# A change to a kernel

A Trainium2 kernel in raw Bass. Each change is traced through the code before it is run; then its result is given, and at the end why.

## The inputs

From the reference program:

~~~python
kernel_name = 'mk_gnn_preln_d1_gnn_r8_ca77dd'
_drawn_inputs = setup_inputs
def setup_inputs(seed: int=0):
    np.random.seed(seed)
    _w = jnp.asarray
    def _rec_inputs():
        import jax
        import jax.numpy as jnp
        _gk = jax.random.key(seed)
        x = -0.000202 + 1 * jax.random.normal(jax.random.fold_in(_gk, 1), (6250, 128), jnp.float32)
        src = jax.random.randint(jax.random.fold_in(_gk, 2), (200000,), 0, 6250, jnp.int32)
        dst = jnp.minimum((6250 * jax.random.uniform(jax.random.fold_in(_gk, 3), (200000,)) ** 2.0).astype(jnp.int32), 49999)
        _o = jnp.argsort(dst, stable=True)
        src = src[_o]
        dst = dst[_o]
        edge_attr_20 = jax.random.uniform(jax.random.fold_in(_gk, 11), (200000, 20), jnp.float32, 0.0, 1)
        edge_weight1 = jax.random.uniform(jax.random.fold_in(_gk, 13), (200000, 1), jnp.float32, 0.0, 1)
        return (x, src, dst, edge_attr_20, edge_weight1)
    x, src, dst, edge_attr_20, edge_weight1 = _rec_inputs()
    def _L0_gnn_setup():
        import jax, jax.numpy as jnp
        import numpy as np
        N_ATOMS = 6250
        N_PAIRS = 200000
        F = 128
        NF = 128
        RBF = 20
        LOG2 = float(np.log(2.0))
        def shifted_softplus(x):
            return jax.nn.softplus(x) - LOG2
        key = jax.random.key(seed)
        ks = jax.random.split(key, 12)
        inv = lambda n: 1.0 / np.sqrt(n)
        return {'atomic_embedding': jax.random.normal(ks[0], (N_ATOMS, F), jnp.float32), 'pair_indices': jax.random.randint(ks[1], (2, N_PAIRS), 0, N_ATOMS, jnp.int32), 'f_ij': jax.random.uniform(ks[2], (N_PAIRS, RBF), jnp.float32), 'f_ij_cutoff': jax.random.uniform(ks[3], (N_PAIRS, 1), jnp.float32), 'W_in': jax.random.normal(ks[4], (F, NF), jnp.float32) * inv(F), 'W_f1': jax.random.normal(ks[5], (RBF, NF), jnp.float32) * inv(RBF), 'b_f1': jnp.zeros((NF,), jnp.float32), 'W_f2': jax.random.normal(ks[6], (NF, NF), jnp.float32) * inv(NF), 'b_f2': jnp.zeros((NF,), jnp.float32), 'W_o1': jax.random.normal(ks[7], (NF, F), jnp.float32) * inv(NF), 'b_o1': jnp.zeros((F,), jnp.float32), 'W_o2': jax.random.normal(ks[8], (F, F), jnp.float32) * inv(F), 'b_o2': jnp.zeros((F,), jnp.float32)}
    _L0_gnn_all = _L0_gnn_setup()
    _L0_gnn_in = {k: v for k, v in _L0_gnn_all.items() if k in ('W_in', 'W_f1', 'b_f1', 'W_f2', 'b_f2', 'W_o1', 'b_o1', 'W_o2', 'b_o2')}
    del _L0_gnn_all
    return {'x': x, 'src': src, 'dst': dst, 'edge_attr_20': edge_attr_20, 'edge_weight1': edge_weight1, 'L0_gnn_W_in': _L0_gnn_in['W_in'], 'L0_gnn_W_f1': _L0_gnn_in['W_f1'], 'L0_gnn_b_f1': _L0_gnn_in['b_f1'], 'L0_gnn_W_f2': _L0_gnn_in['W_f2'], 'L0_gnn_b_f2': _L0_gnn_in['b_f2'], 'L0_gnn_W_o1': _L0_gnn_in['W_o1'], 'L0_gnn_b_o1': _L0_gnn_in['b_o1'], 'L0_gnn_W_o2': _L0_gnn_in['W_o2'], 'L0_gnn_b_o2': _L0_gnn_in['b_o2']}
def setup_inputs(seed=0):
    import zlib
    import numpy as np
    out = dict(_drawn_inputs(seed))
    spreads = {'L0_gnn_b_f1': (0.0, 0.1),
     'L0_gnn_b_f2': (0.0, 0.1),
     'L0_gnn_b_o1': (0.0, 0.1),
     'L0_gnn_b_o2': (0.0, 0.1)}
    factors = {}
    for name, (base, spread) in spreads.items():
        noise = np.random.default_rng([zlib.crc32(name.encode()), seed]).standard_normal(out[name].shape)
        drawn = base * np.exp(spread * noise) if base else spread * noise
        out[name] = jnp.asarray(drawn.astype(out[name].dtype))
    for name, factor in factors.items():
        out[name] = (out[name] * factor).astype(out[name].dtype)
    return out
~~~

## The kernel

This version passes the check below. Parts that the changes do not touch are left out, as marked.

~~~python
from contextlib import ExitStack
import math
import concourse.bass as bass
from concourse import mybir
P = 128
T = 4
CE = P * T
W = 42
KW = 3 * W
U = 16
ON_PE = (3, 7, 11, 15)
BINS = 16
CAP = 64
FIRST_PEELED = 2
SLOTS = 4
FW = P + 1
def gnn_kernel(nc, x, src, src_cols, dst, dst_cols, attr_cols, cutoff_cols, W_in, W_f1, b_f1, W_f2, b_f2, W_o1, b_o1, W_o2, b_o2, out):
    fp32, bf16, fp16, i32, i16 = (mybir.dt.float32, mybir.dt.bfloat16, mybir.dt.float16, mybir.dt.int32, mybir.dt.int16)
    ALU, ACT, AX = mybir.AluOpType, mybir.ActivationFunctionType, mybir.AxisListType
    N, F = x.shape
    NCH, HALVES, RBF, HALF = attr_cols.shape
    assert HALVES == 2 and HALF == CE // 2 and RBF <= 32 and F == P
    G = -(-NCH // P)
    rows_of = [min(P, NCH - g * P) for g in range(G)]
    NB = -(-N // P)
    NLAST = N - (NB - 1) * P
    NQ = -(-NB // 4)
    EB = 3
    NPC = -(-NB // EB)
    assert NLAST == P or (NB % 4 == 1 and NB % EB == 1)
    ACC_ROWS = -(-(N + P) // (10 * P)) * 10 * P
    LN2 = math.log(2.0)
    NU = NCH // U
    NPE = NU * len(ON_PE)
    NL = NB * P // BINS
    JT = BINS * CAP // P
    PC = 3 * F + 2
    NQU = len(ON_PE)
    assert NU >= FIRST_PEELED + 2 and NL <= 512 and NPE % 4 == 0 and NQU % SLOTS == 0 and JT == 2 * SLOTS and F == P
    acc = [nc.dram_tensor(f"acc{t}", (ACC_ROWS, F), fp32, kind="Internal").ap() for t in range(T)]
    xw_parts = nc.dram_tensor("xw_parts", (3, N, F), fp32, kind="Internal").ap()
    src_rows = nc.dram_tensor("src_rows", (NCH, CE), i16, kind="Internal").ap()
    dst_rows = nc.dram_tensor("dst_rows", (NCH, CE), bf16, kind="Internal").ap()
    ctx = ExitStack()
    with ctx:
        def sb(name, shape, dt=fp32):
            return ctx.enter_context(nc.sbuf_tensor(name, shape, dt))
        def sem(name):
            return ctx.enter_context(nc.semaphore(name))
        def high_half(words):
            return words.bitcast(bf16).rearrange("p (n two) -> p n two", two=2)[:, :, 1]
        ident = sb("ident", [P, P])
        ones = sb("ones", [P, P])
        ones_bf = sb("ones_bf", [P, P], bf16)
        column_no = sb("column_no", [P, P])
        row_no = sb("row_no", [P, 1])
        is_row = sb("is_row", [P, 3])
        weight = sb("weight", [P, 1])
        weight_limit = sb("weight_limit", [P, 1])
        weight_bits = sb("weight_bits", [P, 1], i32)
        later_bf = sb("later_bf", [P, P], bf16)
        counting = sb("counting", [P, BINS * CAP], fp16)
        spare_row = sb("spare_row", [P, 1])
        w_in = sb("w_in", [P, F])
        w_f1 = sb("w_f1", [64 + RBF, F])
        w_f2 = sb("w_f2", [P, F])
        w_o1 = sb("w_o1", [P, F])
        w_o2 = sb("w_o2", [P, F])
        bf1 = sb("bf1", [P, 1])
        bf1_negative = sb("bf1_negative", [P, 1])
        bf1_less_ln2 = sb("bf1_less_ln2", [P, P])
        bo1 = sb("bo1", [P, 1])
        bo1_negative = sb("bo1_negative", [P, 1])
        bo1_less_ln2 = sb("bo1_less_ln2", [P, P])
        bf2_row = sb("bf2_row", [P, F])
        bo2_row = sb("bo2_row", [P, F])
        bf2_hi = sb("bf2_hi", [P, F], bf16)
        bf2_mid = sb("bf2_mid", [P, F], bf16)
        bf2_rest = sb("bf2_rest", [P, F])
        bf2_sum = sb("bf2_sum", [P, F])
        bf2_parts = sb("bf2_parts", [P, T, F], bf16)
        stats = sb("stats", [P, NB, 6])
        meanvar = sb("meanvar", [P, NB, 2])
        std = sb("std", [P, NB])
        rstd = sb("rstd", [P, NB])
        region1 = sb("region1", [P, max(3 * G * CE, BINS * NL)])
        src_int = region1[:, 0:NCH * T].bitcast(i32).rearrange("p (c t) -> p c t", t=T)
        dst_f = region1[:, G * CE:2 * G * CE].rearrange("p (g e) -> p g e", g=G)
        accT = region1[:, 0:BINS * NL].rearrange("p (b l) -> p b l", b=BINS)
        pe_src, local_i, bit_i = (region1[:, 2 * G * CE + k * NPE * T:2 * G * CE + (k + 1) * NPE * T].bitcast(i32).rearrange("p (n t) -> p n t", t=T) for k in range(3))
        bin_f = region1[:, 2 * G * CE + 3 * NPE * T:2 * G * CE + 4 * NPE * T].rearrange("p (n t) -> p n t", t=T)
        assert 4 * NPE * T <= G * CE
        region2 = sb("region2", [P, max(NB * F, 4 * T * EB * F, 14 * CE + 6 * T)])
# ... lines 94 to 114 left out
        ZB = 10
        assert ACC_ROWS // P % ZB == 0
        NZ = ACC_ROWS // P // ZB
# ... lines 118 to 133 left out
        widest = sb("widest", [1, 2])
        narrow = sb("narrow", [1, 1])
        in_order = sb("in_order", [1, 1], i32)
        digits = sb("digits", [P, NPE, T, 2])
        rank = sb("rank", [P, T, NPE])
        place_col = sb("place_col", [P, NPE, T])
        rank_max = sb("rank_max", [P, 1])
        attrT = sb("attrT", [64 + RBF, 4, CE // 2])
        dst_b = sb("dst_b", [P, 4, CE], bf16)
        src_b = sb("src_b", [P, 4, CE], i16)
        xwin = sb("xwin", [P, 4, F])
        dst_now = sb("dst_now", [P, 4, T], i32)
        onehot = sb("onehot", [P, 2, CE], bf16)
        moved = sb("moved", [P, 4, T])
        target = sb("target", [P, 4, T], i32)
        ps_all = ctx.enter_context(nc.psum_tensor("ps", [P, 8, 512], fp32))
        ps = [ps_all[:, i, :] for i in range(8)]
        hidden_ps = ps_all[:, 4:6, 0:CE // 2]
        sums_ps = [ps[0][:, t * FW:(t + 1) * FW] for t in range(T - 1)] + [ps[5][:, CE // 2:CE // 2 + FW]]
        binned_ps = ps[1]
        s_xs = [sem(f"x_loaded{k}") for k in range(4)]
        s_w = sem("weights_loaded")
        s_chunks = [sem("src_loaded"), sem("dst_loaded")]
        s_cols = sem("src_columns_loaded")
        s_cut = sem("cutoff_columns_loaded")
        s_iota = sem("iota_done")
        s_const = sem("constants_ready")
        s_zero = sem("zeros_ready")
        s_accz = sem("accumulators_cleared")
        s_var = sem("variance_ready")
        s_std = sem("std_ready")
        s_chain = sem("dve_chain")
        s_norm = sem("normed_ready")
        s_tr = sem("hT_in_psum")
        s_hT = sem("hT_ready")
        s_xw = sem("xw_in_psum")
        s_part = [sem(f"xw_part{k}_ready") for k in range(3)]
        s_parts = [sem("xw_parts_stored_even"), sem("xw_parts_stored_odd")]
        s_shift = sem("bo1_less_ln2_ready")
        s_bias = sem("bias_sums_in_psum")
        s_biasr = sem("bias_rows_ready")
        s_src16 = sem("src_rows_16_ready")
        s_rel = sem("dst_rows_relative_ready")
        s_rows = sem("chunk_rows_stored")
        s_chf = sem("chunk_rows_float_ready")
        s_col = sem("columns_ready")
        s_diag = sem("diagonals_ready")
        s_bps = sem("bases_in_psum")
        s_base = sem("bases_ready")
        s_inbin = sem("bins_ready")
        s_rkps = sem("ranks_in_psum")
        s_rank = sem("ranks_ready")
        s_rmax = sem("rank_maxima_ready")
        s_rmps = sem("rank_maxima_in_psum")
        s_flag = sem("order_flag_ready")
        s_attr = [sem(f"attr_loaded{k}") for k in range(4)]
        s_dstb = [sem(f"dst_rows_loaded{k}") for k in range(4)]
        s_srcb = [sem(f"src_rows_loaded{k}") for k in range(4)]
        s_xwin = [sem(f"window_loaded{k}") for k in range(4)]
        s_dnow = [sem(f"dst_now_loaded{k}") for k in range(4)]
        s_gath = [sem(f"rows_gathered{k}") for k in range(4)]
        s_scat = [sem(f"scattered{t}") for t in range(T)]
        s_last_sum = sem("last_sums_ready")
        s_hp = sem("hidden_in_psum")
        s_size = sem("hidden_size_ready")
        s_exp = sem("hidden_exp_ready")
        s_log = sem("hidden_log_ready")
        s_h = sem("hidden_ready")
        s_oh = sem("onehot_ready")
        s_same = sem("same_ready")
        s_wcol = sem("message_weights_ready")
        s_last = sem("last_x_reloaded")
        s_go = sem("pool_may_go")
        s_sp_go = sem("sync_may_go")
        s_moved = sem("moved_ready")
        s_idx = sem("targets_ready")
        s_xgp = sem("xg_in_psum")
        s_xg = sem("xg_ready")
        s_fp = sem("filter_in_psum")
        s_msg = sem("message_ready")
        s_sp = sem("sums_in_psum")
        s_s = sem("sums_ready")
        s_place = sem("places_ready")
        s_mid = sem("payload_middle_ready")
        s_pay = sem("payload_ready")
        s_binps = sem("binned_in_psum")
        s_binned = sem("binned_ready")
        s_node = sem("in_node_ready")
        s_dense = sem("node_sums_in_psum")
        s_accT = sem("node_sums_added")
        s_accz_T = sem("node_sums_cleared")
        s_ald = [sem(f"acc_loaded{k}") for k in range(4)]
        s_add01 = sem("acc_0_1_added")
        s_add23 = sem("acc_2_3_added")
        s_add = sem("acc_added")
        s_tp = sem("totalT_in_psum")
        s_t = sem("totalT_ready")
        s_o1 = sem("out_hidden_in_psum")
        s_so = sem("out_size_ready")
        s_eo = sem("out_exp_ready")
        s_lo1 = sem("out_log_ready")
        s_o1s = sem("out_hidden_ready")
        s_o2 = sem("out_in_psum")
        s_o = sem("out_ready")
        s_ost = [sem("out_stored_even"), sem("out_stored_odd")]
        s_res = sem("residual_ready")
        def quad(q):
            b = range(4 * q, min(4 * q + 4, NB))
            return b, (NLAST if b[-1] == NB - 1 and NLAST < P else P)
        def piece(q):
            return range(EB * q, min(EB * q + EB, NB))
        def stores_until(q_end, h):
            return len(range(h, q_end, 2))
        x_pieces = [range(k * NB // 4, (k + 1) * NB // 4) for k in range(4)]
        quads_stored = [len(range(h, NQ, 2)) for h in range(2)]
        def halves(columns):
            return columns.rearrange("p (r c) -> p r c", r=2)
        def known(c):
            return type(c) is int
        def on_pe(u, k):
            return k % U in ON_PE and (not known(u) or 0 <= u * U + k < NU * U)
        def exists(u, k):
            return not known(u) or 0 <= u * U + k < NCH
        def pool_chunk(u, k):
            return exists(u, k) and not on_pe(u, k)
        def pe_until(u, k):
            if known(u):
                return sum(1 for c in range(min(u * U + k + 1, NU * U)) if c % U in ON_PE)
            q, r = divmod(k, U)
            return (u + q) * len(ON_PE) + sum(1 for n in ON_PE if n <= r)
        def pool_until(u, k):
            if known(u):
                return max(0, min(u * U + k + 1, NCH)) - pe_until(u, k)
            q, r = divmod(k, U)
            return (u + q) * (U - len(ON_PE)) + (r + 1 - sum(1 for n in ON_PE if n <= r))
        def wait(eng, semaphore, value):
            if CUR[0] and value <= 0:
                raise RuntimeError("NONPOSITIVE " + str(value))
            if not known(value) or value > 0:
                eng.wait_ge(semaphore, value)
        def after(eng, semaphore, u, k):
            wait(eng, semaphore, u * U + k + 1)
        def after_slot(eng, semaphores, u, k, dmas=1):
            if not known(u) or u * U + k >= 0:
                wait(eng, semaphores[k % 4], (u * (U // 4) + k // 4 + 1) * 16 * dmas)
        def src_rows_until(u, k):
            if known(u):
                return sum(1 for c in range(k % 4, u * U + k + 1, 4) if c % U not in ON_PE or c >= NU * U)
            q, r = divmod(k, U)
            ours = [n for n in range(k % 4, U, 4) if n not in ON_PE]
            return (u + q) * len(ours) + sum(1 for n in ours if n <= r)
        BINNED_AT = {4: (0,), 5: (1, 2), 6: (3, 4), 7: (5, 6), 8: (7,)}
        NODES_AT = ((5, 0, (3, 2)), (6, 0, (1, 0)), (7, 1, (3, 2)), (8, 1, (1, 0)))
        DENSE_AT = ((7, 0), (9, 1))
        ADDED_AT = ((8, 0), (10, 1))
        LAST_DENSE = NU * U - U + ON_PE[-1] + DENSE_AT[-1][0]
        EXTRA = 2 * (SLOTS - 1)
        def tile_of(kk_slot, i):
            return (2 * kk_slot + i) % JT
        def binnings(u, k):
            jobs = []
            for off in sorted(BINNED_AT, reverse=True):
                if (k - off) % U in ON_PE and on_pe(u, k - off):
                    jobs += [(pe_until(u, k - off) - 1, ON_PE.index((k - off) % U) % SLOTS, i) for i in BINNED_AT[off]]
            return jobs
        def dense_jobs(u, k, table, lag):
            jobs = []
            for off, i, *more in sorted(table, reverse=True):
                if (k - off) % U in ON_PE and on_pe(u, k - off):
                    jobs.append((pe_until(u, k - off) - 1, ON_PE.index((k - off) % U) % SLOTS, i, *more))
            if known(u):
                e = u * U + k - LAST_DENSE - 1 - lag
                if 0 <= e < EXTRA:
                    jobs.append((NPE + e // 2, e // 2, e % 2, *[(3, 2, 1, 0) for _ in table[0][2:]]))
            return jobs
        def holds(kk, d):
            return not known(kk) or 0 <= kk - d < NPE
        def nodes_until(kk, i):
            if known(kk):
                return sum(sum(1 for d in range(SLOTS) if holds(q, d)) * (2 if q < kk else i + 1) for q in range(kk + 1))
            return kk * (2 * SLOTS) + SLOTS * (i + 1) - SLOTS * (SLOTS - 1)
        def hybrid_steps(eng, step):
            for k in (-2, -1):
                step(0, k)
            for u in range(FIRST_PEELED):
                for k in range(U):
                    step(u, k)
            CUR[0] = 1
            for k in range(U):
                step(FIRST_PEELED, k)
            CUR[0] = 0
            for turn in range(1, NU - FIRST_PEELED - 1):
                for k in range(U):
                    step(turn + FIRST_PEELED, k)
            for c in range((NU - 1) * U, max(NCH + 2, LAST_DENSE + EXTRA + 3)):
                step(c // U, c % U)
        def general_steps(eng, step):
            turns = (NCH - 2 - 6) // 4
            for i in range(-2, 6):
                step(i, i % 4)
            with eng.Fori(0, turns) as turn:
                for j in range(4):
                    step(turn * 4 + (6 + j), (6 + j) % 4)
            for i in range(6 + turns * 4, NCH + 2):
                step(i, i % 4)
        def there(c):
            return not known(c) or 0 <= c < NCH
        def past(eng, semaphore, c, per=1):
            if not known(c) or c >= 0:
                eng.wait_ge(semaphore, c * per + per)
        def past_slot(eng, semaphores, c, slot, dmas=1):
            if not known(c) or c >= 0:
                eng.wait_ge(semaphores[slot], (c - slot) * (4 * dmas) + 16 * dmas)
        def both(eng, value_of, hybrid, general):
            eng.wait_ge(s_flag, 1)
            flag = value_of()
            with eng.If(flag == 1):
                hybrid()
            with eng.Else():
                general()
        CUR = [0]
        block = ctx.enter_context(nc.Block())
        @block.sync
        def _(sp):
            def load_nodes(k):
                b = x_pieces[k]
                whole = b if b[-1] < NB - 1 or NLAST == P else b[:-1]
                sp.dma_start(xs[:, whole[0]:whole[-1] + 1, :],
                             x[whole[0] * P:(whole[-1] + 1) * P, :].rearrange("(b p) f -> p b f", p=P)).then_inc(s_xs[k], 16)
                if len(whole) < len(b):
                    sp.dma_start(xs[0:NLAST, NB - 1, :], x[(NB - 1) * P:N, :]).then_inc(s_xs[k], 16)
            def load_chunks(k):
                tile = chunk_i[:, k]
                for g in range(G):
                    r = rows_of[g]
                    sp.dma_start(tile[0:r, g, :], (src, dst)[k][g * P:g * P + r, :]).then_inc(s_chunks[k], 16)
# ... lines 370 to 379 left out
            def clear(t, k):
                sp.dma_start(acc[t].rearrange("(k p r) f -> k p (r f)", p=P, r=ZB)[k], zeros).then_inc(s_accz, 16)
# ... lines 382 to 384 left out
            def store_rows(semaphore, a, tile):
                for g in range(G):
                    sp.wait_ge(semaphore, g + 1)
                    sp.dma_start(a[g * P:g * P + rows_of[g], :], tile[0:rows_of[g], g, :]).then_inc(s_rows, 16)
# ... lines 389 to 408 left out
            def after_parts():
                for h in range(2):
                    sp.wait_ge(s_parts[h], 16 * 3 * quads_stored[h])
            def load_attr(c, slot):
                for r in range(2):
                    sp.dma_start(attrT[64 * r:64 * r + RBF, slot, :],
                                 attr_cols[bass.ds(c, 1), r, :, :].rearrange("o k e -> k (o e)")).then_inc(s_attr[slot], 16)
            def reload_nodes():
                whole = NB if NLAST == P else NB - 1
                sp.dma_start(xs[:, 0:whole, :], x[0:whole * P, :].rearrange("(b p) f -> p b f", p=P)).then_inc(s_last, 16)
                if NLAST < P:
                    sp.dma_start(xs[0:NLAST, NB - 1, :], x[(NB - 1) * P:N, :]).then_inc(s_last, 16)
            def hybrid_loads():
                def step(u, k):
                    n, slot = k + 2, (k + 2) % 4
                    if exists(u, n):
                        c = u * U + n
                        after(sp, s_hp, u, n - 4)
                        sp.sem_inc(s_sp_go, 1)
                        load_attr(c, slot)
                        after(sp, s_oh, u, n - 4)
                        sp.sem_inc(s_sp_go, 1)
                        sp.dma_start(dst_b[:, slot, :], dst_rows[bass.ds(c, 1), :].to_broadcast([P, CE])).then_inc(s_dstb[slot], 16)
                    if pool_chunk(u, n):
                        wait(sp, s_same, pool_until(u, n - 4))
                        sp.sem_inc(s_sp_go, 1)
                        sp.dma_start(src_b[:, slot, :], src_rows[bass.ds(u * U + n, 1), :].to_broadcast([P, CE])).then_inc(s_srcb[slot], 16)
                    n, slot = k + 1, (k + 1) % 4
                    if exists(u, n):
                        base = sp.value_load(base_row[0:1, bass.ds(u * U + n, 1)], min_val=0, max_val=N - W)
                        after(sp, s_xgp, u, n - 4)
                        sp.sem_inc(s_sp_go, 1)
                        if known(u) and u * U + n == 0:
                            after_parts()
                        sp.dma_start(xwin[0:KW, slot, :], xw_parts[:, bass.ds(base, W), :]).then_inc(s_xwin[slot], 16)
# ... lines 444 to 450 left out
                def step(i, m):
                    c, slot = i + 2, (m + 2) % 4
                    if there(c):
                        past(sp, s_hp, c - 4)
                        sp.sem_inc(s_sp_go, 1)
                        load_attr(c, slot)
                        past(sp, s_same, c - 4)
                        sp.sem_inc(s_sp_go, 1)
                        sp.dma_start(src_b[:, slot, :], src_rows[bass.ds(c, 1), :].to_broadcast([P, CE])).then_inc(s_srcb[slot], 16)
                        past_slot(sp, s_gath, c - 4, slot, T)
                        sp.sem_inc(s_sp_go, 1)
                        sp.dma_start(dst_now[:, slot, :], dst_cols[:, bass.ds(c, 1), :].rearrange("p o t -> p (o t)")).then_inc(s_dnow[slot], 16)
# ... lines 463 to 494 left out
            def scatter(t, slot):
                pool.sem_inc(s_go, 1)
                nc.gpsimd.indirect_dma_start(
                    out=acc[t], out_offset=bass.IndirectOffsetOnAxis(ap=target[:, slot, t:t + 1], axis=0),
                    in_=summed[:, slot, t, 0:F], in_offset=None,
                    compute_op=ALU.add).then_inc(s_scat[t], 16)
            def hybrid_scatters():
                def step(u, k):
                    n = k - 1
                    if pool_chunk(u, n):
                        wait(pool, s_idx, pool_until(u, n))
                        wait(pool, s_s, pool_until(u, n))
                        for t in range(T):
                            wait(pool, s_scat[t], 16 * (pool_until(u, n) - 1))
                            scatter(t, n % 4)
                hybrid_steps(pool, step)
# ... lines 511 to 513 left out
                def step(i, m):
                    c, slot = i + 1, (m + 1) % 4
                    if there(c):
                        past(pool, s_xg, c - 4)
                        past_slot(pool, s_dnow, c, slot)
                        pool.sem_inc(s_go, 1)
                        for t in range(T):
                            nc.gpsimd.indirect_dma_start(
                                out=gathered[:, slot, t, :], out_offset=None, in_=xw_parts[0],
                                in_offset=bass.IndirectOffsetOnAxis(ap=dst_now[:, slot, t:t + 1], axis=0)).then_inc(s_gath[slot], 16)
                    c, slot = i - 1, (m - 1) % 4
                    if there(c):
                        past(pool, s_idx, c)
                        past(pool, s_s, c)
                        for t in range(T):
                            past(pool, s_scat[t], c - 1, 16)
                            scatter(t, slot)
# ... lines 531 to 560 left out
            def relu(q):
                blocks, last = quad(q)
                w = (len(blocks) - 1) * P + last
                act.wait_ge(s_tr, q + 1)
                if q >= 2:
                    act.wait_ge(s_xw, q - 1)
                nc.scalar.activation(hT[:, q % 2, 0:w], ps[q % 2][:, 0:w], ACT.Relu).then_inc(s_hT, 1)
# ... lines 568 to 581 left out
            def softplus(z, bias, a, steps, value):
                nc.scalar.activation(a, z, ACT.Abs, bias=bias).then_inc(steps[0], 1)
                act.wait_ge(steps[0], value)
                nc.scalar.activation(a, a, ACT.Exp, scale=-1.0).then_inc(steps[1], 1)
                act.wait_ge(steps[1], value)
                nc.scalar.activation(a, a, ACT.Ln, bias=1.0).then_inc(steps[2], 1)
            def take_sums(slot):
                nc.scalar.activation(summed[:, slot, T - 1, :], sums_ps[T - 1], ACT.Copy).then_inc(s_last_sum, 1)
                nc.scalar.activation(summed[:, slot, 0:T - 1, :].rearrange("p t c -> p (t c)"), ps[0][:, 0:(T - 1) * FW], ACT.Copy).then_inc(s_s, 1)
# ... lines 591 to 598 left out
                def step(u, k):
                    jobs = binnings(u, k)
                    n = k + 1
                    if exists(u, n):
                        after(act, s_hp, u, n)
                        after(act, s_h, u, n - 2)
                        softplus(hidden_ps, bf1[:, 0:1], halves(hidden_exp[:, n % 2, :]), (s_size, s_exp, s_log), u * U + n + 1)
                    for job in jobs[:1]:
                        take_binned(*job)
                    n = k
                    if exists(u, n):
                        after(act, s_xgp, u, n)
                        after(act, s_msg, u, n - 2)
                        for t in range(T):
                            last = nc.scalar.activation(xg[:, n % 2, t * F:(t + 1) * F], ps[3][:, t * F:(t + 1) * F], ACT.Copy,
                                                        scale=cut_col[:, bass.ds(u * U + n, 1), t])
                        last.then_inc(s_xg, 1)
                    for job in jobs[1:]:
                        take_binned(*job)
                    n = k - 1
                    if pool_chunk(u, n):
                        wait(act, s_sp, pool_until(u, n))
                        for t in range(T):
                            wait(act, s_scat[t], 16 * pool_until(u, n - 4))
                        wait(act, s_moved, pool_until(u, n - 4))
                        take_sums(n % 4)
                hybrid_steps(act, step)
            def general_evacuations():
                def step(i, m):
                    c, odd = i + 1, (m + 1) % 2
                    if there(c):
                        past(act, s_hp, c)
                        past(act, s_h, c - 2)
                        softplus(hidden_ps, bf1[:, 0:1], halves(hidden_exp[:, odd, :]), (s_size, s_exp, s_log), c + 1)
                    c, slot, odd = i, m, m % 2
                    if there(c):
                        past_slot(act, s_gath, c, slot, T)
                        past(act, s_msg, c - 2)
                        for t in range(T):
                            last = nc.scalar.activation(xg[:, odd, t * F:(t + 1) * F], gathered[:, slot, t, :], ACT.Copy,
                                                        scale=cut_col[:, bass.ds(c, 1), t])
                        last.then_inc(s_xg, 1)
                    c, slot = i - 1, (m - 1) % 4
                    if there(c):
                        past(act, s_sp, c)
                        for t in range(T):
                            past(act, s_scat[t], c - 4, 16)
                        past(act, s_moved, c - 4)
                        take_sums(slot)
# ... lines 648 to 664 left out
        def _(dve):
            chain = [0]
            def link(ins):
                chain[0] += 1
                ins.then_inc(s_chain, 1)
                dve.wait_ge(s_chain, chain[0])
            V = nc.vector
            V.memset(ones[:, :], 1.0)
            V.memset(ones_bf[:, :], 1.0)
            dve.wait_ge(s_iota, 3)
            V.tensor_scalar(ident[:, :], column_no[:, :], row_no[:, 0:1], None, ALU.is_equal)
            link(V.tensor_scalar(weight_bits[:, :], row_no[:, 0:1], -1.0, 127.0 + 63.0, ALU.mult, ALU.add))
            link(V.tensor_scalar(weight[:, :].bitcast(i32), weight_bits[:, :], 23, None, ALU.logical_shift_left))
# ... lines 678 to 683 left out
            for k in range(3):
                V.tensor_scalar(is_row[:, k:k + 1], row_no[:, 0:1], float(k), None, ALU.is_equal)
            V.tensor_scalar(spare_row[:, :], row_no[:, 0:1], float(N), None, ALU.add).then_inc(s_const, 1)
            dve.wait_ge(s_const, 1)
# ... lines 688 to 719 left out
            def normalize(q):
                for b in quad(q)[0]:
                    r = P if b < NB - 1 else NLAST
                    last = V.tensor_scalar(normed[0:r, b, :], xs[0:r, b, :], meanvar[0:r, b, 0:1], rstd[0:r, b:b + 1],
                                           ALU.subtract, ALU.mult)
                last.then_inc(s_norm, 1)
# ... lines 726 to 758 left out
            def bases():
                dve.wait_ge(s_bps, 1)
                V.tensor_copy(base_row[0:1, 0:NCH], ps[6][0:1, 0:NCH]).then_inc(s_base, 1)
                link(V.tensor_reduce(widest[0:1, 0:1], ps[7][0:1, 0:NCH], AX.X, ALU.max))
            def bins():
                dve.wait_ge(s_cols, 16)
                dve.wait_ge(s_src16, G)
                dve.wait_ge(s_iota, 3)
                for r, k in enumerate(ON_PE):
                    last = V.tensor_copy(pe_src[:, :, :].rearrange("p (u r) t -> p u r t", r=len(ON_PE))[:, :, r, :],
                                         src_int[:, 0:NU * U, :].rearrange("p (u k) t -> p u k t", k=U)[:, :, k, :])
                link(last)
                V.tensor_scalar(local_i[:, :, :], pe_src[:, :, :], 4, None, ALU.logical_shift_right)
                link(V.tensor_scalar(pe_src[:, :, :], pe_src[:, :, :], BINS - 1, None, ALU.bitwise_and))
                V.tensor_scalar(bit_i[:, :, :], local_i[:, :, :], 1, None, ALU.bitwise_and)
                link(V.tensor_copy(bin_f[:, :, :], pe_src[:, :, :]))
                V.tensor_copy(digits[:, :, :, 1], bit_i[:, :, :])
                V.tensor_tensor(digits[:, :, :, 0], local_i[:, :, :], bit_i[:, :, :], ALU.subtract)
                for t in range(T):
                    V.tensor_tensor(in_bin[:, t, :, :], bin_f[:, :, t].unsqueeze(2).to_broadcast([P, NPE, BINS]),
                                    counting[:, 0:BINS].unsqueeze(1).to_broadcast([P, NPE, BINS]), ALU.is_equal).then_inc(s_inbin, 1)
            def ranks(j):
                t, h = divmod(j, 2)
                half = slice(h * (NPE // 2), (h + 1) * (NPE // 2))
                n = NPE // 4
                counts = ps_all[:, 4:6, 0:n * BINS].rearrange("p s (n b) -> p s n b", b=BINS)
                own = in_bin[:, t, half, :].rearrange("p (s n) b -> p s n b", s=2)
                dve.wait_ge(s_rkps, j + 1)
                for s in range(2):
                    last = V.tensor_tensor(counts[:, s], counts[:, s], own[:, s], ALU.mult)
                link(last)
                V.tensor_reduce(rank[:, t, half].rearrange("p (s n) -> p s n", s=2), counts, AX.X, ALU.add).then_inc(s_rank, 1)
            def flag():
                dve.wait_ge(s_rank, 2 * T)
                V.scalar_tensor_tensor(place_col[:, :, :].rearrange("p n t -> p t n"), bin_f[:, :, :].rearrange("p n t -> p t n"), float(CAP),
                                       rank[:, :, :], ALU.mult, ALU.add)
                V.tensor_reduce(rank_max[:, :], rank[:, :, :].rearrange("p t n -> p (t n)"), AX.X, ALU.max).then_inc(s_rmax, 1)
                dve.wait_ge(s_rmps, 1)
                link(V.tensor_reduce(widest[0:1, 1:2], ps[7][0:1, 0:P], AX.X, ALU.max))
                link(V.tensor_scalar(narrow[0:1, 0:1], widest[0:1, 0:1], float(W), None, ALU.is_lt))
                V.scalar_tensor_tensor(in_order[0:1, 0:1], widest[0:1, 1:2], float(CAP), narrow[0:1, 0:1],
                                       ALU.is_lt, ALU.mult).then_inc(s_flag, 1)
            normalize(0)
            normalize(1)
            for q in range(NQ + 2):
                if q >= 2:
                    less_high(q - 2, 1)
                if q + 2 < NQ:
                    normalize(q + 2)
                if q == 2:
                    extremes(range(0, (G + 1) // 2))
                if q == 3:
                    extremes(range((G + 1) // 2, G))
                if q == 4:
                    diagonals()
                if q == 8:
                    bases()
                if 1 <= q <= NQ:
                    less_high(q - 1, 0)
            bins()
            for j in range(2 * T):
                ranks(j)
            flag()
            dve.wait_ge(s_col, 1)
            dve.wait_ge(s_tr, NQ)
            V.tensor_copy(message[:, :, :, F:FW].rearrange("p h t o -> p (h t) o"),
                          weight[:, 0:1].unsqueeze(1).to_broadcast([P, 2 * T, 1])).then_inc(s_wcol, 1)
            def duplicates(c, slot, same_half):
                V.tensor_tensor(same_half.rearrange("p (t e) -> p t e", t=T),
                                src_b[:, slot, :].rearrange("p (t e) -> p t e", t=T),
                                src_col[:, bass.ds(c, 1), :].rearrange("p o t -> p (o t)").unsqueeze(2).to_broadcast([P, T, P]),
                                ALU.is_equal).then_inc(s_same, 1)
            def move(slot):
                V.tensor_scalar(moved[:, slot, :], summed[:, slot, :, F], weight_limit[:, 0:1], spare_row[:, 0:1], ALU.is_gt, ALU.mult).then_inc(s_moved, 1)
            def aim(c, slot):
                V.tensor_tensor(target[:, slot, :], moved[:, slot, :], src_col[:, bass.ds(c, 1), :].rearrange("p o t -> p (o t)"),
                                ALU.max).then_inc(s_idx, 1)
            def combine(odd):
                V.scalar_tensor_tensor(halves(hidden[:, odd, :]), hidden_ps, bf1_negative[:, 0:1], halves(hidden_exp[:, odd, :]),
                                       ALU.max, ALU.add).then_inc(s_h, 1)
            def hybrid_work():
                def places(u, n, tiles):
                    kk = pe_until(u, n) - 1
                    h = ON_PE.index(n % U) % 2
                    if tiles[0] == 0:
                        wait(dve, s_binps, (kk - 1) * JT)
                    for t in tiles:
                        V.tensor_scalar(place[:, h, t, :], counting[:, :], place_col[:, bass.ds(kk, 1), t], None,
                                        ALU.is_equal).then_inc(s_place, 1)
                def step(u, k):
                    n = k - 2
                    if pool_chunk(u, n):
                        wait(dve, s_s, pool_until(u, n))
                        move(n % 4)
                        wait(dve, s_moved, pool_until(u, n))
                        for t in range(T):
                            wait(dve, s_scat[t], 16 * pool_until(u, n - 4))
                        aim(u * U + n, n % 4)
                    n = k + 1
                    if exists(u, n):
                        after_slot(dve, s_dstb, u, n)
                        after(dve, s_xgp, u, n - 2)
                        V.tensor_scalar(onehot[0:KW, n % 2, :], dst_b[0:KW, n % 4, :], row_in_window[0:KW, 0:1], None,
                                        ALU.is_equal).then_inc(s_oh, 1)
                        after(dve, s_log, u, n)
                        after(dve, s_fp, u, n - 1 - 1)
                        combine(n % 2)
                    for kk, h, i in dense_jobs(u, k, ADDED_AT, 1):
                        j = tile_of(h, i)
                        wait(dve, s_dense, kk * 2 + i + 1)
                        into = accT[:, 2 * j:2 * j + 2, :]
                        if known(kk) and kk < SLOTS:
                            V.tensor_copy(into, ps_all[:, 6:8, 0:NL]).then_inc(s_accT, 1)
                        else:
                            wait(dve, s_accT, (kk - SLOTS) * 2 + i + 1)
                            V.tensor_tensor(into, into, ps_all[:, 6:8, 0:NL], ALU.add).then_inc(s_accT, 1)
                    n = k
                    if pool_chunk(u, n):
                        wait(dve, s_srcb[n % 4], 16 * src_rows_until(u, n))
                        wait(dve, s_sp, pool_until(u, n - 2))
                        duplicates(u * U + n, n % 4, same[:, n % 2, :])
                    if exists(u, n):
                        after(dve, s_fp, u, n)
                        after(dve, s_xg, u, n)
                        filtered = ps[2].rearrange("p (t f) -> p t f", t=T)
                        gate = xg[:, n % 2, :].rearrange("p (t f) -> p t f", t=T)
                        if on_pe(u, n):
                            kk = pe_until(u, n) - 1
                            wait(dve, s_binps, (kk - 1) * JT)
                            V.tensor_tensor(payload[:, ON_PE.index(n % U) % 2, :, 0:F], filtered, gate, ALU.mult).then_inc(s_msg, 1)
                            places(u, n, (0, 1))
                        else:
                            V.tensor_tensor(message[:, n % 2, :, 0:F], filtered, gate, ALU.mult).then_inc(s_msg, 1)
                    n = k - 1
                    if on_pe(u, n):
                        kk = pe_until(u, n) - 1
                        h = ON_PE.index(n % U) % 2
                        whole, middle, low = (payload[:, h, :, i * F:(i + 1) * F] for i in range(3))
                        def top(i):
                            return payload_high[:, h, :, i * F:(i + 1) * F]
                        after(dve, s_msg, u, n)
                        V.tensor_copy(payload[:, h, :, 3 * F:PC], digits[:, bass.ds(kk, 1), :, :].rearrange("p o t d -> p (o t) d"))
                        V.tensor_tensor(middle, whole, top(0), ALU.subtract).then_inc(s_mid, 1)
                        wait(dve, s_mid, kk + 1)
                        V.tensor_tensor(low, middle, top(1), ALU.subtract).then_inc(s_pay, 1)
                    if on_pe(u, k - 2):
                        places(u, k - 2, (2,))
                    if on_pe(u, k - 3):
                        places(u, k - 3, (3,))
                    for kk, h, i, ages in dense_jobs(u, k, NODES_AT, 0):
                        j = tile_of(h, i)
                        wait(dve, s_dense, kk * 2 + i - 1)
                        for d in ages:
                            if holds(kk, d):
                                slot = (h - d) % SLOTS
                                wait(dve, s_binned, (kk - d) * JT + i + 2 * d + 1)
                                V.tensor_scalar(in_node[:, i, slot, :], counting[:, 0:NL], binned[:, slot, j, 3 * F:3 * F + 1],
                                                binned[:, slot, j, 3 * F + 1:PC], ALU.subtract, ALU.is_equal).then_inc(s_node, 1)
                hybrid_steps(dve, step)
                dve.wait_ge(s_accT, 2 * NPE + EXTRA)
            def general_work():
                V.memset(accT, 0.0).then_inc(s_accz_T, 1)
                dve.wait_ge(s_accz_T, 1)
                def step(i, m):
                    c, slot = i - 2, (m - 2) % 4
                    if there(c):
                        past(dve, s_s, c)
                        move(slot)
                        past(dve, s_moved, c)
                        for t in range(T):
                            past(dve, s_scat[t], c - 4, 16)
                        aim(c, slot)
                    c, odd = i + 1, (m + 1) % 2
                    if there(c):
                        past(dve, s_log, c)
                        past(dve, s_fp, c - 2)
                        combine(odd)
                    c, slot, odd = i, m, m % 2
                    if there(c):
                        past_slot(dve, s_srcb, c, slot)
                        past(dve, s_sp, c - 2)
                        duplicates(c, slot, same[:, odd, :])
                        past(dve, s_fp, c)
                        past(dve, s_xg, c)
                        V.tensor_tensor(message[:, odd, :, 0:F], ps[2].rearrange("p (t f) -> p t f", t=T),
                                        xg[:, odd, :].rearrange("p (t f) -> p t f", t=T), ALU.mult).then_inc(s_msg, 1)
# ... lines 945 to 971 left out
            def out_hidden(q):
                n, h = len(piece(q)) * P, q % 2
                dve.wait_ge(s_lo1, q + 1)
                if q >= 2:
                    dve.wait_ge(s_o2, q - 1)
                V.scalar_tensor_tensor(hid_o[:, h, 0:n], ps[4 + h][:, 0:n], bo1_negative[:, 0:1], log_o[:, h, 0:n], ALU.max, ALU.add).then_inc(s_o1s, 1)
# ... lines 978 to 989 left out
                    with_pe_part(q - 1)
                if 2 <= q < NPC + 2:
                    out_hidden(q - 2)
                if q >= 3:
                    finish(q - 3)
        @block.tensor
        def _(pe):
            MM, TR = nc.tensor.matmul, nc.tensor.transpose
            pe.wait_ge(s_const, 1)
            def tr(q):
                blocks, last = quad(q)
                pe.wait_ge(s_norm, q + 1)
                if q >= 2:
                    pe.wait_ge(s_hT, q - 1)
                for j, b in enumerate(blocks):
                    r = last if j == len(blocks) - 1 else P
                    ins = TR(ps[q % 2][:, j * P:j * P + r], normed[0:r, b, :], ident[0:r, 0:r])
                ins.then_inc(s_tr, 1)
            def product(q):
                blocks, last = quad(q)
                pe.wait_ge(s_hT, q + 1)
                if q >= 2:
                    pe.wait_ge(s_part[0], q - 1)
                for j, b in enumerate(blocks):
                    r = last if j == len(blocks) - 1 else P
                    ins = MM(ps[2 + q % 2][0:r, j * F:(j + 1) * F], hT[:, q % 2, j * P:j * P + r], w_in[:, :], start=True, stop=True)
                ins.then_inc(s_xw, 1)
            def bases():
                pe.wait_ge(s_diag, 1)
                pe.wait_ge(s_biasr, 1)
                for k in range(2):
                    for g in range(G):
                        r = rows_of[g]
                        ins = MM(ps[6 + k][:, g * P:g * P + r], ones[0:r, :], diag[0:r, g, k, 0:r], start=True, stop=True)
                ins.then_inc(s_bps, 1)
            def ranks(j):
                t, h = divmod(j, 2)
                n = NPE // 4
                pe.wait_ge(s_inbin, t + 1)
                wait(pe, s_rank, j)
                for s in range(2):
                    first = h * (NPE // 2) + s * n
                    for b in range(t + 1):
                        ins = MM(ps[4 + s][:, 0:n * BINS], ones_bf[:, :] if b < t else later_bf[:, :],
                                 in_bin[:, b, first:first + n, :].rearrange("p n b -> p (n b)"), start=(b == 0), stop=(b == t))
                ins.then_inc(s_rkps, 1)
            pe.wait_ge(s_w, 16 * 10)
            pe.wait_ge(s_shift, 1)
            MM(ps[6][:, 0:F], bf1_less_ln2[:, :], w_f2[:, :], start=True, stop=True)
            MM(ps[6][:, F:2 * F], bo1_less_ln2[:, :], w_o2[:, :], start=True, stop=True).then_inc(s_bias, 1)
            for q in range(NQ + 1):
                if q < NQ:
                    tr(q)
                if q >= 1:
                    product(q - 1)
                    if q == 7:
                        bases()
            for j in range(2 * T):
                ranks(j)
            pe.wait_ge(s_rmax, 1)
            TR(ps[7][0:1, 0:P], rank_max[:, 0:1], ident[:, :]).then_inc(s_rmps, 1)
            def hidden_product(slot):
                for r in range(2):
                    rows = slice(64 * r, 64 * r + RBF)
                    ins = MM(hidden_ps[:, r, :], w_f1[rows, :], attrT[rows, slot, :], start=True, stop=True)
                ins.then_inc(s_hp, 1)
            def filter_product(odd):
                MM(ps[2], ones_bf[:, :], bf2_parts[:, :, :].rearrange("p t f -> p (t f)"), start=True, stop=False, skip_group_check=True)
                for t in range(T):
                    ins = MM(ps[2][:, t * F:(t + 1) * F], hidden[:, odd, t * P:(t + 1) * P], w_f2[:, :],
                             start=False, stop=(t == T - 1), skip_group_check=True)
                ins.then_inc(s_fp, 1)
            def same_product(odd, tiles):
                for t in tiles:
                    ins = MM(sums_ps[t], same[:, odd, t * P:(t + 1) * P], message[:, odd, t, :], start=True, stop=True)
                return ins
            payload_high = payload.rearrange("p h t c -> p (h t c)").bitcast(bf16).rearrange(
                "p (h t c two) -> p h t c two", h=2, t=T, two=2)[:, :, :, :, 1]
            def bin_up(kk, h, i):
                j = tile_of(h, i)
                if i == 0:
                    wait(pe, s_pay, kk + 1)
                    wait(pe, s_place, T * (kk + 1))
                wait(pe, s_binned, kk * JT + i)
                for t in range(T):
                    ins = MM(binned_ps[:, 0:PC], place[:, h % 2, t, j * P:(j + 1) * P], payload_high[:, h % 2, t, :],
                             start=(t == 0), stop=(t == T - 1))
                ins.then_inc(s_binps, 1)
            def add_nodes(kk, h, i):
                j = tile_of(h, i)
                wait(pe, s_node, nodes_until(kk, i))
                wait(pe, s_accT, kk * 2 + i)
                ages = [d for d in (3, 2, 1, 0) if holds(kk, d)]
                for d in ages:
                    slot = (h - d) % SLOTS
                    for part in range(3):
                        for r in range(2):
                            rows = slice(r * CAP, (r + 1) * CAP)
                            ins = MM(ps[6 + r][:, 0:NL], binned[rows, slot, j, part * F:(part + 1) * F], in_node[rows, i, slot, :],
                                     start=(d == ages[0] and part == 0), stop=(d == ages[-1] and part == 2))
                ins.then_inc(s_dense, 1)
            def hybrid_products():
                def step(u, k):
                    jobs = binnings(u, k)
                    for job in jobs[:1]:
                        bin_up(*job)
                    n = k + 1
                    if exists(u, n):
                        after_slot(pe, s_attr, u, n, 2)
                        after(pe, s_h, u, n - 1)
                        wait(pe, s_last_sum, pool_until(u, n - 3))
                        hidden_product(n % 4)
                    n = k
                    if exists(u, n):
                        after(pe, s_oh, u, n)
                        after_slot(pe, s_xwin, u, n)
                        after(pe, s_xg, u, n - 1)
                        for t in range(T):
                            ins = MM(ps[3][:, t * F:(t + 1) * F], onehot[0:KW, n % 2, t * P:(t + 1) * P],
                                     high_half(xwin[0:KW, n % 4, :]), start=True, stop=True)
                        ins.then_inc(s_xgp, 1)
                        after(pe, s_h, u, n)
                        after(pe, s_msg, u, n - 1)
                        filter_product(n % 2)
                    for job in dense_jobs(u, k, DENSE_AT, 0):
                        add_nodes(*job)
                    for job in jobs[1:]:
                        bin_up(*job)
                    n = k - 1
                    if pool_chunk(u, n):
                        wait(pe, s_same, pool_until(u, n))
                        after(pe, s_msg, u, n)
                        wait(pe, s_s, pool_until(u, n) - 1)
                        same_product(n % 2, range(T - 1))
                        if exists(u, n + 2):
                            after(pe, s_h, u, n + 2)
                        same_product(n % 2, (T - 1,)).then_inc(s_sp, 1)
                hybrid_steps(pe, step)
            def general_products():
                def step(i, m):
                    c, slot = i + 1, (m + 1) % 4
                    if there(c):
                        past_slot(pe, s_attr, c, slot, 2)
                        past(pe, s_h, c - 1)
                        past(pe, s_last_sum, c - 3)
                        hidden_product(slot)
                    c, odd = i, m % 2
                    if there(c):
                        past(pe, s_h, c)
                        past(pe, s_msg, c - 1)
                        filter_product(odd)
                    c, odd = i - 1, (m - 1) % 2
                    if there(c):
                        past(pe, s_same, c)
                        past(pe, s_msg, c)
                        past(pe, s_s, c - 1)
                        same_product(odd, range(T - 1))
                        if there(c + 2):
                            past(pe, s_h, c + 2)
                        same_product(odd, (T - 1,)).then_inc(s_sp, 1)
                general_steps(pe, step)
            pe.wait_ge(s_wcol, 1)
            both(pe, lambda: pe.value_load(in_order[0:1, 0:1], min_val=0, max_val=1), hybrid_products, general_products)
            for q in range(NPC + 2):
                if q < NPC:
# ... lines 1155 to 1176 left out
_WEIGHTS = ['L0_gnn_W_in', 'L0_gnn_W_f1', 'L0_gnn_b_f1', 'L0_gnn_W_f2', 'L0_gnn_b_f2', 'L0_gnn_W_o1', 'L0_gnn_b_o1',
            'L0_gnn_W_o2', 'L0_gnn_b_o2']
def kernel(**inputs):
# ... lines 1180 to 1188 left out
    def rows(a, mode):
        return _np.pad(a.reshape(edges), (0, spare), mode=mode).reshape(chunks, CE)
    def columns(a):
        return a.reshape(chunks, T, P).transpose(2, 0, 1)
# ... lines 1193 to 1206 left out
    for name, a in laid.items():
        a = _np.ascontiguousarray(a)
        arrays[f"in_{name}_dram"] = a
        args.append(nc.dram_tensor(f"in_{name}_dram", a.shape, _mybir.dt.from_np(a.dtype), kind="ExternalInput").ap())
    shape = arrays["in_x_dram"].shape
    args.append(nc.dram_tensor("out_dram", shape, _mybir.dt.float32, kind="ExternalOutput").ap())
# ... lines 1213 to 1216 left out
~~~

## The check

Each version is built for the chip and then run in the instruction-level simulator with its race detector on. The run must end, and the outputs must be finite and agree with the reference within bounds. A version can fail by a data race, a semaphore race, a deadlock, NaN or inf, wrong values, a read of memory that it has not written, or a refusal by the build. The simulator fills memory that was never written with NaN and refuses most reads of bytes that still belong to an earlier tile.

## Change 1, to the kernel above

~~~diff
--- before.py
+++ after.py
@@ -7,8 +7,8 @@
 CE = P * T
 W = 42
 KW = 3 * W
-U = 16
-ON_PE = (3, 7, 11, 15)
+U = 28
+ON_PE = (3, 6, 10, 13, 17, 20, 24, 27)
 BINS = 16
 CAP = 64
 FIRST_PEELED = 2
@@ -213,7 +213,7 @@
         s_msg = sem("message_ready")
         s_sp = sem("sums_in_psum")
         s_s = sem("sums_ready")
-        s_place = sem("places_ready")
+        s_place = [sem("places_ready_even"), sem("places_ready_odd")]
         s_mid = sem("payload_middle_ready")
         s_pay = sem("payload_ready")
         s_binps = sem("binned_in_psum")
@@ -844,7 +844,7 @@
                         wait(dve, s_binps, (kk - 1) * JT)
                     for t in tiles:
                         V.tensor_scalar(place[:, h, t, :], counting[:, :], place_col[:, bass.ds(kk, 1), t], None,
-                                        ALU.is_equal).then_inc(s_place, 1)
+                                        ALU.is_equal).then_inc(s_place[h], 2)
                 def step(u, k):
                     n = k - 2
                     if pool_chunk(u, n):
@@ -1069,7 +1069,7 @@
                 j = tile_of(h, i)
                 if i == 0:
                     wait(pe, s_pay, kk + 1)
-                    wait(pe, s_place, T * (kk + 1))
+                    wait(pe, s_place[h % 2], T * (kk - h % 2 + 2))
                 wait(pe, s_binned, kk * JT + i)
                 for t in range(T):
                     ins = MM(binned_ps[:, 0:PC], place[:, h % 2, t, j * P:(j + 1) * P], payload_high[:, h % 2, t, :],
~~~

### Trace

1. The diff, hunk by hunk.
   - `U = 28` and eight entries in `ON_PE` alter NU, NPE, NQU, the step offsets, the shapes of `digits`, `rank`, `place_col` and the ranks products, and the slot arithmetic.
   - `s_place` becomes a list of two semaphores.
   - `places` increments `s_place[h]` by 2 per tile, on DVE.
   - `bin_up` waits on `s_place[h % 2]` for `T * (kk - h % 2 + 2)`, on PE.

2. Constants. There are 200000 edges over CE = 512, so NCH = 391. NU = 391 // 28 = 13 and NPE = 13 × 8 = 104. The assertions hold: NU >= 4, 104 % 4 = 0, NQU % SLOTS = 8 % 4 = 0, JT = 8 = 2 × SLOTS, and NL = 49 × 8 = 392 <= 512. `assert 4 * NPE * T <= G * CE` gives 1664 <= 2048. The ranks products use n = 26 and 26 × 16 = 416 columns, inside one 512-word bank. The SBUF growth in the printed tensors is 256 B for `digits` and 128 B each for `rank` and `place_col`, per partition.

3. Slots. 28 divides by 4 and by 2, so `k % 4` and `n % 2` still follow the global chunk number. `after_slot` uses `U // 4` = 7 per turn, which is exact. The steps are Python integers, so `pe_until` and `pool_until` count directly.

4. `s_place`. Is the new target right? DVE at step 6 issues tiles 0 and 1 of chunk 6 before `places(u, k - 3, (3,))` for chunk 3, so one shared count would mix the chunks. For kk = 0, h = 0: four increments of 2 give 8, and the wait is 4 × (0 + 2) = 8. For kk = 1, h = 1: 8, against 4 × (1 − 1 + 2) = 8. For kk = 2, h = 0: 16 against 16. Within one parity, chunks lie seven or more steps apart, so tile 3 of one precedes tile 0 of the next. The index in `places` is `ON_PE.index(n % U) % 2`; `bin_up` takes `% SLOTS` and then `% 2`, the same parity. This handoff closes.

5. The gaps in `ON_PE` are now 3, 4, 3, 4, 3, 4, 3, and 4 across the turn. `BINNED_AT` is unchanged and spreads the eight tiles of a chunk over offsets 4 to 8. Do two chunks three steps apart still bin in order?
   - Chunk 3 (kk = 0): step 7 tile 0, step 8 tiles 1, 2, step 9 tiles 3, 4, step 10 tiles 5, 6, step 11 tile 7.
   - Chunk 6 (kk = 1): step 10 tile 0, step 11 tiles 1, 2, and so on.
   - With the earlier gap of 4, chunk 7's tile 0 fell at step 11, after chunk 3's tile 7, because `sorted(BINNED_AT, reverse=True)` puts offset 8 first.
   
   Now `binnings(0, 10)` yields `(0, 0, 5), (0, 0, 6), (1, 1, 0)`. Sorting orders jobs within a step only; tile 7 of kk = 0 belongs to step 11.

6. PE at step 10. `jobs[:1]` issues tile 5. Later `jobs[1:]` issues tile 6 and then `bin_up(1, 1, 0)`, which runs `wait(pe, s_binned, kk * JT + i)` with value 1 × 8 + 0 = 8. By then PE has issued tiles 0 to 6, seven products that increment `s_binps`. The eighth is `bin_up(0, 0, 7)`, at the top of PE's step 11, behind this wait in the same instruction stream.

7. Can `s_binned` reach 8 otherwise? The body of `take_binned` is left out. Its callers on ACT pass one job per product; the PE wait `kk * JT + i` and DVE's `(kk - d) * JT + i + 2 * d + 1` both count one increment per tile. ACT's list for step 10 has the same three jobs; its third concerns a product PE has not made. Seven tiles evacuated give 7, so the wait for 8 cannot end.

8. Earlier stops: DVE at step 10 needs `s_binps` >= (2 − 1) × 8 before writing chunk 10's payload half. That too depends on tile 7, stuck behind PE's wait. `add_nodes(0, 0, 0)` at PE step 10 precedes `jobs[1:]` and needs `s_node` >= 1, written at DVE step 8 once `s_binned` >= 1. It does not block first.

9. Is the hybrid branch taken? A bin holds on average 512 / 16 = 32 of a chunk's edges with a spread near 5.5, against CAP = 64. A chunk at the sparse end spans about 2 × 6250 × 512 / 200000 = 32 nodes, under W = 42. The flag should be 1, and the hybrid steps run. In them the `CUR[0]` check covers turn 2, where these targets are positive, so the builder's raise is not reached.

10. Weighing: the split semaphore is sound and the sizes fit. The order of binning products is not: PE waits for an evacuation of a product that it issues later, on every schedule, in the first turn. The forecast is a deadlock on `s_binned` at step 10.

Verdict before the run: it deadlocks (chance of passing: 4 in 100).

### Result

The version deadlocked.

~~~text
DeadlockException: Deadlock detected!
simulate(): machine quiescent with 15 timeline(s) still parked — deadlock:
  Core 0: PE waits for ACT, ACT waits for PE.
  The program has branches, so an instruction said to be still to come may never run.
  Core 0: PE is stuck at I-39879 (Matmult, kernel.py:1075): binned_ready (Sem195) is 7 and must be >= 8. ACT I-17678 (Activation, kernel.py:597) would add 1, but ACT is stuck at it; 824 more instructions would add to it.
  Core 0: ACT is stuck at I-17678 (Activation, kernel.py:597): binned_in_psum (Sem194) is 7 and must be >= 9. PE I-39882 (Matmult, kernel.py:1075) would add 1, but comes 3 instructions after I-39879, where PE is stuck; 824 more instructions would add to it.
  Core 0: SP is stuck at I-553 (EventSemaphore, just before kernel.py:435): same_ready (Sem177) is 8 and must be >= 9. DVE I-28454 (TensorTen
~~~

## Trying a fix

Steps 5 to 7 found it: PE's `binned_ready` wait for 8 and ACT's `binned_in_psum` wait for 9 belong to kk = 1, tile 0. Tile 7 must precede offset 4 of a chunk three steps later; `BINNED_AT` alone permits that, keeping eight `ON_PE` entries.

~~~diff
--- before.py
+++ after.py
@@ -283,5 +283,5 @@
             ours = [n for n in range(k % 4, U, 4) if n not in ON_PE]
             return (u + q) * len(ours) + sum(1 for n in ours if n <= r)
-        BINNED_AT = {4: (0,), 5: (1, 2), 6: (3, 4), 7: (5, 6), 8: (7,)}
+        BINNED_AT = {4: (0,), 5: (1, 2), 6: (3, 4), 7: (5, 6, 7)}
         NODES_AT = ((5, 0, (3, 2)), (6, 0, (1, 0)), (7, 1, (3, 2)), (8, 1, (1, 0)))
         DENSE_AT = ((7, 0), (9, 1))
~~~

Step 10 now lists tiles 5, 6, 7 of kk = 0 before tile 0 of kk = 1 on both engines. DVE's payload wait at step 10 needs tile 7, which PE can issue after ACT's evacuations without that payload. Dense products stay ordered: offset 9 of one chunk meets offset 6 of the next. The remaining risk is the hidden slot wait in `take_binned` or a left-out buffer layout; both likely hold. Chance of passing: 84 in 100.

The patched version passed the check.

The pass confirms that the order of binnings was the fault and, for the simulator, settles the slot wait in `take_binned` and the buffer layout, which the forecast guessed from left-out lines; a chip did not run it. The patch cures the fault with no added wait and keeps eight `ON_PE` entries. It gives up offset 8 as a place for tile 7: three binnings now share offset 7. The split of `s_place` was not tested alone.

## Why change 1 failed

The deciding rule is in the code: the counted waits on `s_binned` and `s_binps` need tiles binned in chunk order, because each target is built from `kk`, the chunk's place among the `ON_PE` chunks, times eight, with the tile number added where one tile is waited for.

In the original kernel all gaps are 4, the turn boundary included. Tile 7 (offset 8) and the next tile 0 (offset 4) shared a step, and `sorted(BINNED_AT, reverse=True)` put tile 7 first. A chip would hang too, since the Trainium skill's page on PSUM says matmuls start and complete in program order; not run there.

The trace in hindsight. The forecast of the deadlock was right, and steps 5 and 6 decided it.

Step 8 is false where it says `s_node` >= 1 is "written at DVE step 8". `NODES_AT` gives chunk 3 at step 8 only the ages (3, 2), which `holds(0, d)` rejects; age 0 comes with `(6, 0, (1, 0))`, at step 9. That wait was still met before the stop.

Step 7 rested on the left-out body of `take_binned`. The message settles one increment per tile: 104 × 8 = 832 in all, less seven done and the one stuck, leaves the 824 it names. The run also reached the hybrid binnings, which settles the branch estimated in step 9. The patched version then passed with `U`, `ON_PE` and the split `s_place` as the change set them.

To carry over. When the spacing of scheduled work items changes, lay one item's last offset against the next item's first offset at the smallest gap. Check that every in-order engine still issues the jobs in the order that its counted waits assume.
